# Feed-forward matmul moved to a three-part bf16 split with DMA transposes, with the sign-weight preparation, buffer reuse and step timing reworked around it

A Trainium2 kernel in Tile, reviewed for correctness before it was run.

## The reference

~~~python
import numpy as np
import jax
import jax.numpy as jnp
def _softmax(x, axis=-1):
    return jax.nn.softmax(x, axis=axis)
def _gelu(x):
    return jax.nn.gelu(x, approximate=True)
def _silu(x):
    return jax.nn.silu(x)
def _sigmoid(x):
    return jax.nn.sigmoid(x)
def _layernorm(x, axis=-1, eps=1e-05):
    m = jnp.mean(x, axis=axis, keepdims=True)
    v = jnp.var(x, axis=axis, keepdims=True)
    return (x - m) / jnp.sqrt(v + eps)
def _scatter_add(tgt, idx, src, axis=0):
    return tgt.at[idx].add(src)
def _segment_sum(src, seg, n):
    return jax.ops.segment_sum(src, seg, n)
kernel_name = 'mk_seq_postln_d1_jaxref_r2_810fc7'
def setup_inputs(seed: int=0):
    np.random.seed(seed)
    _w = jnp.asarray
    def _L0_attn_setup():
        import jax, jax.numpy as jnp
        import numpy as np
        NUM_HEADS = 16
        key = jax.random.key(seed)
        kx, kq, kk, kv = jax.random.split(key, 4)
        N, S, D = (2, 2048, 512)
        scale = 1.0 / np.sqrt(D)
        x = jax.random.normal(kx, (N, S, D), dtype=jnp.float32)
        Wq = jax.random.normal(kq, (D, D), dtype=jnp.float32) * scale
        Wk = jax.random.normal(kk, (D, D), dtype=jnp.float32) * scale
        Wv = jax.random.normal(kv, (D, D), dtype=jnp.float32) * scale
        return {'x': x, 'Wq': Wq, 'Wk': Wk, 'Wv': Wv}
    _L0_attn_in = _L0_attn_setup()
    def _L0_ffn_setup():
        import jax, jax.numpy as jnp
        import numpy as np
        MAX_VAL = 100.0
        key = jax.random.key(seed)
        k1, k2, k3 = jax.random.split(key, 3)
        B, S, D_IN, D_OUT = (4, 4096, 512, 512)
        x = jax.random.normal(k1, (B, S, D_IN), dtype=jnp.float32)
        weights = jax.random.normal(k2, (D_OUT, D_IN), dtype=jnp.float32)
        scale = jnp.ones((D_OUT,), dtype=jnp.float32)
        bias = jax.random.normal(k3, (D_OUT,), dtype=jnp.float32)
        return {'x': x, 'weights': weights, 'scale': scale, 'bias': bias}
    _L0_ffn_in = _L0_ffn_setup()
    _d = {'L0_attn_x': _L0_attn_in['x'], 'L0_attn_Wq': _L0_attn_in['Wq'], 'L0_attn_Wk': _L0_attn_in['Wk'], 'L0_attn_Wv': _L0_attn_in['Wv'], 'L0_ffn_weights': _L0_ffn_in['weights'], 'L0_ffn_scale': _L0_ffn_in['scale'], 'L0_ffn_bias': _L0_ffn_in['bias']}
    _x0 = _d['L0_attn_x']
    _d['L0_attn_x'] = jax.random.normal(jax.random.fold_in(jax.random.key(seed), 1), (4, 2048, 512), dtype=_x0.dtype)
    del _x0
    return _d
def reference(L0_attn_x, L0_attn_Wq, L0_attn_Wk, L0_attn_Wv, L0_ffn_weights, L0_ffn_scale, L0_ffn_bias):
    def _L0_attn_ref(x, Wq, Wk, Wv):
        import jax, jax.numpy as jnp
        import numpy as np
        NUM_HEADS = 16
        N, S, D = x.shape
        H = NUM_HEADS
        hd = D // H
        q = (x @ Wq.T).reshape(N, S, H, hd).transpose(0, 2, 1, 3)
        k = (x @ Wk.T).reshape(N, S, H, hd).transpose(0, 2, 1, 3)
        v = (x @ Wv.T).reshape(N, S, H, hd).transpose(0, 2, 1, 3)
        energy = jnp.einsum('nhqd,nhkd->nhqk', q, k)
        attn = jax.nn.softmax(energy / jnp.sqrt(jnp.float32(hd)), axis=3)
        out = jnp.einsum('nhql,nhld->nhqd', attn, v)
        return out.transpose(0, 2, 1, 3).reshape(N, S, D)
    def _L0_ffn_ref(x, weights, scale, bias):
        import jax, jax.numpy as jnp
        import numpy as np
        MAX_VAL = 100.0
        w = (weights >= 0.0).astype(x.dtype) * 2.0 - 1.0
        y = jnp.einsum('bsi,oi->bso', x, w)
        y = y * scale + bias
        y = jnp.clip(y, -MAX_VAL, MAX_VAL)
        return y
    x = L0_attn_x
    x = _layernorm(x + _L0_attn_ref(x, L0_attn_Wq, L0_attn_Wk, L0_attn_Wv), axis=-1)
    x = _layernorm(x + _L0_ffn_ref(x, L0_ffn_weights, L0_ffn_scale, L0_ffn_bias), axis=-1)
    return x
_drawn_inputs = setup_inputs
def setup_inputs(seed=0):
    import zlib
    import numpy as np
    out = dict(_drawn_inputs(seed))
    spreads = {'L0_ffn_scale': (1.0, 0.2)}
    factors = {}
    for name, (base, spread) in spreads.items():
        noise = np.random.default_rng([zlib.crc32(name.encode()), seed]).standard_normal(out[name].shape)
        drawn = base * np.exp(spread * noise) if base else spread * noise
        out[name] = jnp.asarray(drawn.astype(out[name].dtype))
    for name, factor in factors.items():
        out[name] = (out[name] * factor).astype(out[name].dtype)
    return out
~~~

## The kernel before

This version passed the check below.

~~~python
import math
from collections import defaultdict
from contextlib import ExitStack
import concourse.bass as bass
import concourse.tile as tile
from concourse import mybir
from concourse.bass import ds, ts
from concourse.masks import make_identity
from concourse._compat import with_exitstack
F32 = mybir.dt.float32
BF16 = mybir.dt.bfloat16
AF = mybir.ActivationFunctionType
ALU = mybir.AluOpType
AX = mybir.AxisListType
PSUM = bass.MemoryType.PSUM
@with_exitstack
def kernel_body(
    ctx: ExitStack,
    tc: tile.TileContext,
    x: bass.AP,
    wq: bass.AP,
    wk: bass.AP,
    wv: bass.AP,
    w_ffn: bass.AP,
    ffn_scale: bass.AP,
    ffn_bias: bass.AP,
    out: bass.AP,
):
    nc = tc.nc
    B, S, D = x.shape
    P = 128
    H = 16
    HD = D // H
    HG = 4
    NG = H // HG
    DC = D // P
    QB = 512
    NQB = S // QB
    NTQ = QB // P
    NT = S // P
    NKB = S // QB
    EPS = 1e-5
    MAX_VAL = 100.0
    SM_SCALE = 1.0 / math.sqrt(HD)
    STEPS = NQB * NT
    THIRDS = (0, 172, 344, D)
    LEAD = NT + 6
    ctx.enter_context(tc.manual_schedule())
    const = ctx.enter_context(tc.tile_pool(name="const", bufs=1))
    xpool = ctx.enter_context(tc.tile_pool(name="xpool", bufs=2))
    stage = ctx.enter_context(tc.tile_pool(name="stage", bufs=4))
    mpool = ctx.enter_context(tc.tile_pool(name="mpool", bufs=2))
    cpool = ctx.enter_context(tc.tile_pool(name="cpool", bufs=2))
    dram = ctx.enter_context(tc.tile_pool(name="dram", bufs=1, space=bass.MemoryType.DRAM))
    xtpool = ctx.enter_context(tc.tile_pool(name="xtpool", bufs=NQB))
    kpool = ctx.enter_context(tc.tile_pool(name="kpool", bufs=2))
    qpool = ctx.enter_context(tc.tile_pool(name="qpool", bufs=3))
    vpool = ctx.enter_context(tc.tile_pool(name="vpool", bufs=2))
    ppool = ctx.enter_context(tc.tile_pool(name="ppool", bufs=4))
    apool = ctx.enter_context(tc.tile_pool(name="apool", bufs=2))
    work = ctx.enter_context(tc.tile_pool(name="work", bufs=2))
    once = ctx.enter_context(tc.tile_pool(name="once", bufs=1))
    small = ctx.enter_context(tc.tile_pool(name="small", bufs=2))
    psum = ctx.enter_context(tc.tile_pool(name="psum", bufs=1, space=PSUM))
    ps = psum.tile([P, 8, QB], F32, name="ps")
    clock = {"PE": 0.0, "ACT": 0.0, "DVE": 0.0}
    free_at = [0.0] * 8
    form = [None]
    def take():
        i = min(range(8), key=lambda k: free_at[k])
        clock["PE"] = max(clock["PE"], free_at[i])
        free_at[i] = math.inf
        return i
    def runs(shape, us):
        clock["PE"] += us + (0.1 if form[0] != shape else 0.0)
        form[0] = shape
    def spend(engine, us, ready=0.0):
        clock[engine] = max(clock[engine], ready) + us
        return clock[engine]
    def give(i, engine, us):
        free_at[i] = spend(engine, us, clock["PE"] + 0.2) + 0.1
    def cols_of(i, a, b):
        return ps[:, i, : a * b].rearrange("p (a b) -> p a b", a=a)
    ident = const.tile([P, P], F32, name="ident")
    make_identity(nc, ident)
    ones_bf = const.tile([P, P], BF16, name="ones_bf")
    nc.vector.memset(ones_bf, 1.0)
    ones = const.tile([P, HD], F32, name="ones")
    nc.vector.memset(ones, 1.0)
    power = const.tile([P, NTQ], F32, name="power")
    nc.vector.memset(power, -0.5)
    eps_t = const.tile([P, 1], F32, name="eps_t")
    nc.vector.memset(eps_t, EPS)
    split = [const.tile([P, NTQ, HG, HD], BF16, name=f"split{i}") for i in range(2)]
    for t in split:
        nc.gpsimd.memset(t, 0.0)
    def load_weight(w, name):
        if name == "ws":
            raw = xpool.tile([P, DC, D], F32, tag="xg", name="raw_ws")
        else:
            raw = ppool.tile([P, DC, D], F32, tag="p", name=f"raw_{name}")
        rows = w.rearrange("(c p) i -> p c i", p=P)
        for cols in [slice(0, D)] if name in ("wv", "ws") else [ts(ic, P) for ic in range(DC)]:
            nc.scalar.dma_start(out=raw[:, :, cols], in_=rows[:, :, cols])
        return raw
    wT = {}
    def transpose_weight(name, ic):
        if ic == 0:
            wT[name] = const.tile([P, DC, D], F32, name=f"{name}T")
        i = take()
        pt = cols_of(i, DC, P)
        for oc in range(DC):
            nc.tensor.transpose(pt[:, oc, :], raws[name][:, oc, ts(ic, P)], ident)
        runs("full", 0.44)
        nc.scalar.copy(wT[name][:, ic, :].rearrange("p (c o) -> p c o", c=DC), pt)
        give(i, "ACT", 0.6)
    def sign_weights():
        ws = raws["ws"]
        nc.gpsimd.tensor_scalar(ws, ws, 0.0, 2.0, ALU.is_ge, ALU.mult)
        for oc in range(DC):
            nc.gpsimd.tensor_scalar(
                ws[:, oc, :], ws[:, oc, :], 1.0, scale_t[:, oc : oc + 1], ALU.subtract, ALU.mult
            )
    raws = {n: load_weight(w, n) for n, w in (("wk", wk), ("wq", wq))}
    scale_t = const.tile([P, DC], F32, name="scale_t")
    bias_bc = const.tile([P, D], F32, name="bias_bc")
    def load_rest():
        for n, w in (("wv", wv), ("ws", w_ffn)):
            raws[n] = load_weight(w, n)
        nc.sync.dma_start(out=scale_t, in_=ffn_scale.rearrange("(c p) -> p c", p=P))
        nc.sync.dma_start(out=bias_bc, in_=ffn_bias.partition_broadcast(P))
    xT = {}
    xin = {}
    res = {}
    xg = {}
    xc = {}
    kT = {}
    qT = {}
    vv = {}
    negm = {}
    parts = {}
    acc = {}
    last_p = {}
    outs = {}
    rec = {}
    sums_of = {}
    coming = [(b, g, j) for b in range(B) for g in range(NQB) for j in range(NTQ)]
    def load_x():
        if coming:
            b, g, j = coming.pop(0)
            xin[b, g, j] = stage.tile([P, D], F32, tag="xs", name="xs")
            nc.sync.dma_start(out=xin[b, g, j], in_=x[b, ds(g * QB + j * P, P), :])
    def transpose_x(b, g, j):
        if j == 0:
            xT[b, g] = xtpool.tile([P, DC, QB], F32, tag="xT", name=f"xT_{b}_{g}")
        xs = xin.pop((b, g, j))
        i = take()
        pt = cols_of(i, DC, P)
        for c in range(DC):
            nc.tensor.transpose(pt[:, c, :], xs[:, ts(c, P)], ident)
        runs("full", 0.44)
        nc.scalar.copy(xT[b, g][:, :, ts(j, P)], pt)
        give(i, "ACT", 0.6)
        load_x()
    def piece(lhs, rhs, dst):
        i = take()
        pp = ps[:, i, :P]
        for c in range(DC):
            nc.tensor.matmul(
                pp, lhsT=lhs(c), rhs=rhs(c), start=(c == 0), stop=(c == DC - 1)
            )
        runs("full", 0.89)
        nc.scalar.copy(dst, pp)
        give(i, "ACT", 0.27)
    def tokens(n, t):
        return lambda c: xT[n // NG, t // NTQ][:, c, ts(t % NTQ, P)]
    def weights(name, n):
        return lambda c: wT[name][:, c, ts(n % NG, P)]
    def project_k(n, t):
        if n not in kT:
            kT[n] = kpool.tile([P, S], F32, tag="kT", name="kT")
        piece(weights("wk", n), tokens(n, t), kT[n][:, ts(t, P)])
    def project_q(n, t):
        qb, j = divmod(t, NTQ)
        if (n, qb) not in qT:
            qT[n, qb] = qpool.tile([P, QB], F32, tag="qT", name="qT")
        piece(weights("wq", n), tokens(n, t), qT[n, qb][:, ts(j, P)])
    def project_v(n, t):
        if n not in vv:
            vv[n] = vpool.tile([P, NT, P], F32, tag="vv", name="vv")
        piece(tokens(n, t), weights("wv", n), vv[n][:, t, :])
    def max_unit(n, qb, u, between):
        qc, kb = divmod(u, NKB)
        if u == 0:
            parts[n, qb] = small.tile([P, NTQ, HG, NKB], F32, tag="part", name="part")
        part = parts[n, qb]
        if n == qb == 0:
            kb, qc = divmod(u, NTQ)
        banks = [take() for _ in range(HG)]
        for h in range(HG):
            rows = slice(h * HD, (h + 1) * HD)
            nc.tensor.matmul(
                ps[:, banks[h], :], lhsT=qT[n, qb][rows, ts(qc, P)],
                rhs=kT[n][rows, ts(kb, QB)], start=True, stop=True,
            )
        runs("rows", 0.86)
        def row_max(h, src):
            nc.vector.tensor_reduce(
                part[:, qc, h : h + 1, kb], src, AX.X, ALU.max, negate=True
            )
        for h in range(HG - 1):
            row_max(h, ps[:, banks[h], :])
            give(banks[h], "DVE", 0.6)
            if h == 0 and between is not None:
                max_parts(*between, banks[h])
                give(banks[h], "DVE", 1.25)
        moved = mpool.tile([P, QB], F32, tag="moved", name="moved")
        nc.scalar.copy(moved, ps[:, banks[-1], :])
        give(banks[-1], "ACT", 0.6)
        def later():
            row_max(HG - 1, moved)
            spend("DVE", 0.6, clock["ACT"])
        return later
    def max_parts(n, qb, i):
        part = parts.pop((n, qb))
        nm = cols_of(i, NTQ, HG)
        sp = split[qb % 2]
        nc.vector.tensor_reduce(nm, part, AX.X, ALU.min)
        nc.vector.tensor_copy(sp[:, :, :, 0], nm)
        nc.vector.tensor_tensor(nm, nm, sp[:, :, :, 0], ALU.subtract)
        nc.vector.tensor_copy(sp[:, :, :, 1], nm)
        nc.vector.tensor_tensor(sp[:, :, :, 2], nm, sp[:, :, :, 1], ALU.subtract)
        negm[n, qb] = small.tile([P, QB], BF16, tag="negm", name="negm")
        nc.sync.dma_start_transpose(
            out=negm[n, qb].rearrange("p (t q) -> p t q", t=NTQ),
            in_=sp.rearrange("p t h d -> p (t h d)"),
        )
    def is_last(n, qb):
        return n == B * NG - 1 and qb == NQB - 1
    def scores(n, qb, kc):
        banks = [take() for _ in range(HG)]
        for h in range(HG):
            rows = slice(h * HD, (h + 1) * HD)
            nc.tensor.matmul(
                ps[:, banks[h], :], lhsT=ones_bf[rows, :], rhs=negm[n, qb][rows, :],
                start=True, stop=False,
            )
        for h in range(HG):
            rows = slice(h * HD, (h + 1) * HD)
            nc.tensor.matmul(
                ps[:, banks[h], :], lhsT=kT[n][rows, ts(kc, P)], rhs=qT[n, qb][rows, :],
                start=False, stop=True,
            )
        runs("rows", 1.08)
        p = ppool.tile([P, HG, QB], F32, tag="p", name="p")
        for h in range(HG):
            nc.scalar.activation(p[:, h, :], ps[:, banks[h], :], AF.Exp, scale=SM_SCALE)
            give(banks[h], "ACT", 0.49)
        return p
    def weighted(pair):
        b = take()
        pb = ps[:, b, :]
        for i, (n, qb, kc, p) in enumerate(pair):
            for h in range(HG):
                cols = slice(h * HD, (h + 1) * HD)
                nc.tensor.matmul(
                    pb[cols, :], lhsT=vv[n][:, kc, cols], rhs=p[:, h, :],
                    start=(i == 0), stop=(i == 1),
                )
        runs("cols", 1.75)
        n, qb, kc, _ = pair[0]
        if is_last(n, qb) and kc >= NT // 2:
            last_sums(pair)
        if kc == 0:
            outs[n, qb] = once.tile([P, QB], F32, tag="oT", name="oT", bufs=2)
            nc.vector.tensor_copy(outs[n, qb], pb)
        else:
            nc.vector.tensor_tensor(outs[n, qb], pb, outs[n, qb], ALU.add)
        give(b, "DVE", 0.6)
    def add_up(n, qb, kc, p, before):
        if kc == 1:
            acc[n, qb] = apool.tile([P, HG, QB], F32, tag="acc", name="acc")
        if 0 < kc < (NT // 2 if is_last(n, qb) else NT - 1):
            a = acc[n, qb]
            nc.gpsimd.tensor_tensor(a, before if kc == 1 else a, p, ALU.add)
        if kc == NT - 1:
            last_p[n, qb] = p
    def ones_times(b, p, start, stop):
        for h in range(HG):
            nc.tensor.matmul(
                ps[h * HD : (h + 1) * HD, b, :], lhsT=ones, rhs=p[:, h, :],
                start=start, stop=stop,
            )
        runs("cols", 0.86)
    sums = []
    def last_sums(pair):
        for n, qb, kc, p in pair:
            if kc == NT // 2:
                sums.append(take())
            ones_times(sums[0], p, kc == NT // 2, kc == NT - 1)
            if kc == NT - 3:
                ones_times(sums[0], acc.pop((n, qb)), False, False)
    def denominators(n, qb):
        if is_last(n, qb):
            b = sums[0]
        else:
            b = take()
            ones_times(b, last_p.pop((n, qb)), True, False)
            ones_times(b, acc.pop((n, qb)), False, True)
        dT = once.tile([P, QB], F32, tag="dT", name="dT")
        nc.scalar.copy(dT, ps[:, b, :])
        give(b, "ACT", 0.6)
        acc[n, qb] = dT
        if not is_last(n, qb):
            columns_of_sums(n, qb)
            at(step[0] + 2, reciprocals, n, qb)
    def turn_back(src):
        i = take()
        pt = cols_of(i, NTQ, P)
        for t in range(NTQ):
            nc.tensor.transpose(pt[:, t, :], src[:, ts(t, P)], ident)
        runs("full", 0.44)
        return i, pt.rearrange("p t (h r) -> p t h r", h=HG)
    def columns_of_sums(n, qb):
        dT = acc.pop((n, qb))
        rows = dram.tile([HG, QB], F32, tag="sums", name="sums", bufs=2)
        nc.sync.dma_start(out=rows, in_=dT.rearrange("(h r) q -> h r q", h=HG)[:, 0, :])
        sums_of[n, qb] = small.tile([P, HG * NTQ], F32, tag="sums", name="sums")
        with nc.allow_non_contiguous_dma(reason="2048 single sums"):
            nc.sync.dma_start(
                out=sums_of[n, qb], in_=rows.rearrange("h (t p) -> p (h t)", p=P)
            )
    def reciprocals(n, qb):
        rec[n, qb] = small.tile([P, NTQ, HG, 1], F32, tag="rec", name="rec")
        if is_last(n, qb):
            i, pd = turn_back(acc.pop((n, qb)))
            nc.vector.reciprocal(rec[n, qb], pd[:, :, :, 0:1])
            give(i, "DVE", 0.3)
        else:
            by_head = sums_of.pop((n, qb)).rearrange("p (h t) -> p t h", h=HG)
            nc.vector.reciprocal(rec[n, qb][:, :, :, 0], by_head)
    def load_columns(n, qb):
        b, g = divmod(n, NG)
        if n == B * NG - 1:
            return
        xc[n, qb] = cpool.tile([P, NTQ, P], F32, tag="xc", name="xc")
        nc.sync.dma_start(
            out=xc[n, qb],
            in_=x[b, ds(qb * QB, QB), ts(g, P)].rearrange("(j p) d -> p j d", p=P),
        )
    def add_attention(n, qb):
        b, g = divmod(n, NG)
        i, pt = turn_back(outs.pop((n, qb)))
        by = rec.pop((n, qb)).to_broadcast([P, NTQ, HG, HD])
        nc.vector.tensor_tensor(pt, pt, by, ALU.mult)
        last = n == B * NG - 1
        cols = xg[b, qb][:, :, ts(g, P)] if last else xc.pop((n, qb))
        heads = cols.rearrange("p t (h r) -> p t h r", h=HG)
        nc.vector.tensor_tensor(heads, pt, heads, ALU.add)
        give(i, "DVE", 1.25)
        if last:
            return
        if g == 0:
            res[b, qb] = dram.tile([QB, D], F32, tag=f"res{qb}", name=f"res_{b}_{qb}", bufs=2)
        nc.sync.dma_start(
            out=res[b, qb][:, ts(g, P)].rearrange("(j p) d -> p j d", p=P), in_=cols
        )
    class Finish:
        def __init__(self, b, g):
            self.b, self.g = b, g
            self.mv, self.rs, self.nb, self.nT, self.rows_rs = {}, {}, {}, {}, {}
        def load_last(self):
            rows = ds(self.g * QB, QB)
            t = xtpool.tile([P, NTQ, D], F32, tag="xT", name="xg_last")
            done = slice(0, (NG - 1) * P)
            nc.sync.dma_start(
                out=t[:, :, done],
                in_=res.pop((self.b, self.g))[:, done].rearrange("(j p) d -> p j d", p=P),
            )
            nc.sync.dma_start(
                out=t[:, :, done.stop :],
                in_=x[self.b, rows, done.stop :].rearrange("(j p) d -> p j d", p=P),
            )
            xg[self.b, self.g] = t
        def load(self):
            xg[self.b, self.g] = xpool.tile([P, NTQ, D], F32, tag="xg", name="xg")
            nc.sync.dma_start(
                out=xg[self.b, self.g],
                in_=res.pop((self.b, self.g)).rearrange("(j p) d -> p j d", p=P),
            )
        def row(self, j):
            return xg[self.b, self.g][:, j, :]
        def stats(self, i, j):
            if j == 0:
                self.mv[i] = small.tile([P, NTQ, 2], F32, tag=f"mv{i}", name="mv")
            st = small.tile([P, 6], F32, tag="st", name="st")
            nc.vector.bn_stats(st, self.row(j))
            nc.vector.bn_aggr(self.mv[i][:, j, :], st)
            spend("DVE", 0.85)
        def rstd(self, i, a=0, z=NTQ):
            ve = small.tile([P, z - a], F32, tag=f"ve{z - a}", name="ve")
            nc.scalar.activation(ve, self.mv[i][:, a:z, 1], AF.Identity, bias=eps_t)
            rs = small.tile([P, z - a], F32, tag=f"rs{i}{z - a}", name="rs", bufs=4 // (z - a) + 1)
            nc.gpsimd.tensor_tensor(rs, ve, power[:, a:z], ALU.pow)
            for j in range(a, z):
                self.rs[i, j] = rs[:, j - a : j - a + 1]
            self.rows_rs[i, a] = rs
        def shift(self, i, a=0, z=NTQ):
            neg = small.tile([P, z - a], F32, tag=f"neg{z - a}", name="neg")
            nc.scalar.activation(neg, self.rows_rs.pop((i, a)), AF.Identity, scale=-1.0)
            nb = small.tile([P, z - a], F32, tag=f"nb{i}{z - a}", name="nb", bufs=4 // (z - a) + 1)
            for j in range(a, z):
                self.nb[i, j] = nb[:, j - a : j - a + 1]
                nc.scalar.activation(
                    self.nb[i, j], self.mv[i][:, j, 0:1], AF.Identity,
                    scale=neg[:, j - a : j - a + 1],
                )
            spend("ACT", 0.25 + 0.2 * (z - a))
        def norm(self, i, j):
            nc.scalar.activation(
                self.row(j), self.row(j), AF.Identity,
                bias=self.nb[i, j], scale=self.rs[i, j],
            )
            spend("ACT", 0.8)
        def turn(self, j):
            i = take()
            pt = cols_of(i, DC, P)
            for c in range(DC):
                nc.tensor.transpose(pt[:, c, :], self.row(j)[:, ts(c, P)], ident)
            runs("full", 0.44)
            self.nT[j] = work.tile([P, DC, P], F32, tag="nT", name="nT", bufs=4)
            nc.scalar.copy(self.nT[j], pt)
            give(i, "ACT", 0.6)
        def ffn(self, j, third):
            cols = slice(0, D) if third is None else slice(THIRDS[third], THIRDS[third + 1])
            i = take()
            py = ps[:, i, : cols.stop - cols.start]
            for c in range(DC):
                nc.tensor.matmul(
                    py, lhsT=self.nT[j][:, c, :], rhs=wT["ws"][:, c, cols],
                    start=(c == 0), stop=(c == DC - 1),
                )
            runs("full", 6.8e-3 * (cols.stop - cols.start))
            nc.vector.tensor_tensor(py, py, bias_bc[:, cols], ALU.add)
            nc.vector.tensor_scalar(py, py, MAX_VAL, -MAX_VAL, ALU.min, ALU.max)
            dst = self.row(j)[:, cols]
            nc.vector.tensor_tensor(dst, dst, py, ALU.add)
            give(i, "DVE", 0.5 + 3.1e-3 * (cols.stop - cols.start))
        def store_tile(self, j):
            nc.sync.dma_start(
                out=out[self.b, ds(self.g * QB + j * P, P), :], in_=self.row(j)
            )
        def store(self):
            nc.sync.dma_start(
                out=out[self.b, ds(self.g * QB, QB), :].rearrange("(j p) d -> p j d", p=P),
                in_=xg.pop((self.b, self.g)),
            )
    N = B * NG
    total = N * STEPS
    ahead = {}
    behind = defaultdict(list)
    tasks = {"col": [], "small": [], "big": []}
    def at(step, f, *args):
        behind[step].append(lambda: f(*args))
    def task(kind, first, last, f, *args, after=None, gap=1):
        tasks[kind].append((last, first, len(tasks[kind]), f, args, after, gap))
        return kind, len(tasks[kind]) - 1
    def finish(b, qb, a, every, w, lag):
        f = Finish(b, qb)
        at(a, f.load)
        for j in range(NTQ):
            at(a + 2 + j, f.stats, 1, j)
        at(a + 6, f.rstd, 1)
        at(a + 7 + lag, f.shift, 1)
        for j in range(NTQ):
            t = a + 8 + lag + every * j
            at(t, f.norm, 1, j)
            turned = task("small", t + 1, t + 3, f.turn, j)
            for k in range(3):
                task("big", t + 2, t + w, f.ffn, j, k, after=turned)
            at(t + w, f.stats, 2, j)
        e = a + 9 + lag + every * (NTQ - 1) + w
        at(e, f.rstd, 2)
        at(e + 1 + lag, f.shift, 2)
        for j in range(NTQ):
            at(e + 2 + lag + j, f.norm, 2, j)
        at(e + 5 + lag, f.store)
    def finish_last(qb, last):
        f = Finish(B - 1, qb)
        at(last - 9, f.load_last)
        a = last + 7
        late = qb == NQB - 2
        for j in range(NTQ):
            at(a + j // 2, f.stats, 1, j)
        at(a + 2, f.rstd, 1)
        at(a + 4, f.shift, 1)
        ffns = []
        for j in range(NTQ):
            t = a + 5 + (j if late else 2 * j)
            by = t + 6
            at(t, f.norm, 1, j)
            if late:
                by = total + (-1, 1, 4, 5)[j]
            turned = task("small", t + 1, t + 3, f.turn, j, after=ffns[j - 2] if j > 1 else None)
            for k in [None] if late else range(3):
                ffn = task("big", by if late else t + 2, by, f.ffn, j, k, after=turned)
            ffns.append(ffn)
            at(by + late, f.stats, 2, j)
        e = total + 7 if late else a + 18
        at(e, f.rstd, 2)
        at(e + 2, f.shift, 2)
        for j in range(NTQ):
            at(e + 3 + j, f.norm, 2, j)
        at(e + 7, f.store)
    def finish_end(qb, last):
        f = Finish(B - 1, qb)
        at(last - 9, f.load_last)
        for j in range(NTQ + 1):
            if j < NTQ:
                at(total + 3, f.stats, 1, j)
                at(total + 3, f.rstd, 1, j, j + 1)
            if j:
                at(total + 3, f.shift, 1, j - 1, j)
                at(total + 3, f.norm, 1, j - 1)
        for j in range(NTQ):
            t = total + (6, 6, 7, 8)[j]
            turned = task("small", t, t, f.turn, j)
            t = total + 7 + j
            task("big", t, t, f.ffn, j, None, after=turned)
            at(t, f.stats, 2, j)
            at(t, f.rstd, 2, j, j + 1)
            at(t + 1, f.shift, 2, j, j + 1)
            at(t + 1, f.norm, 2, j)
            at(t + 1, f.store_tile, j)
    turned = {}
    start = -LEAD - 5
    for ic in range(DC):
        task("small", -10, -2, transpose_weight, "wv", ic)
        task("small", 4, 60, transpose_weight, "ws", ic)
    at(-LEAD - 2, load_rest)
    at(-8, sign_weights)
    for n in range(N):
        b, g = divmod(n, NG)
        s0 = n * STEPS
        ready = [s0 - STEPS + 1] * NQB
        for i in range(NQB):
            if g:
                break
            first = start if n == 0 else s0 - STEPS + (2, 10, 20, 31)[i]
            last = -LEAD + NTQ * i - (2 if i else 6) if n == 0 else first + (12, 12, 11, 8)[i]
            for j in range(NTQ):
                turned[b, i, j] = task("small", first, last, transpose_x, b, i, j)
            ready[i] = first
        for t in range(NT):
            i, j = divmod(t, NTQ)
            free = s0 - STEPS + 1 if n else start
            task("big", max(free, ready[i]), s0 - LEAD - 1 + i * (1 if n else NTQ),
                 project_k, n, t, after=turned[b, i, j])
            last = s0 + NT * i - LEAD + NTQ * j - 1
            if n == 0 and i == 0:
                last = -LEAD - 1 + j
            if g == NG - 1:
                last = min(last, s0 + (0, 9, 19, 30)[i])
            task("big", max(s0 + NT * (i - 2), start), last, project_q, n, t,
                 after=turned[b, i, j])
            last = s0 + t
            if g == NG - 1:
                last = min(last, s0 + (0, 9, 19, 30)[i])
            task("big", max(s0 - STEPS + 2, ready[i], -6), last, project_v, n, t,
                 after=turned[b, i, j])
        for qb in range(NQB):
            first = s0 + NT * qb
            last = first + NT - 1
            ahead[first - 5] = n, qb
            at(last + 2, load_columns, n, qb)
            w = 0 if n == N - 1 else 6
            d = last + 2 if is_last(n, qb) else last + 3
            t = task("col", d, d + w, denominators, n, qb)
            if is_last(n, qb):
                t = task("small", d + 1, d + 1, reciprocals, n, qb, after=t)
                task("small", d + 2, d + 2, add_attention, n, qb, after=t)
            else:
                task("small", d + 3, d + 4 + w, add_attention, n, qb, after=t, gap=3)
            if g == NG - 1:
                if b < B - 1:
                    every = 13 if b < B - 2 else 11
                    finish(b, qb, (b + 1) * NG * STEPS + qb * (5 * every - 1), every, every, 3)
                else:
                    (finish_end if is_last(n, qb) else finish_last)(qb, last)
    def on_vector(t):
        return t[3].__name__ == "ffn"
    def plan(quota=None):
        gone = {kind: set() for kind in tasks}
        done, steps, used = {}, defaultdict(list), defaultdict(int)
        def may(kind, s):
            some = (t for t in tasks[kind] if t[1] <= s and t[2] not in gone[kind])
            return [t for t in some if t[5] is None or done.get(t[5], s) + t[6] <= s]
        s = start
        while any(len(gone[kind]) < len(tasks[kind]) for kind in tasks):
            middle = 0 <= s < total
            soon = s + 2 if 0 <= s + 1 < total else s + 1
            group, at_n = divmod(s, STEPS)
            if not middle:
                most = {"col": 1, "small": 1, "big": 1}
            elif s % 2:
                most = {"small": 1, "big": 2}
            else:
                most = {"col": 1}
            heavy = s in ahead
            for kind in most:
                some = sorted(may(kind, s))
                must = [t for t in some if t[0] < soon]
                can = [t for t in some if t[0] >= soon]
                k = most[kind]
                if kind == "small" and middle and len(some) > 3:
                    k = 2
                if kind == "big" and s < 0 and len(some) > 1 and some[1][0] <= s + 4:
                    k = 2
                if kind == "big" and middle:
                    if quota is not None and not heavy:
                        k = max(1, min(k, -(-quota[group] * (at_n + 1) // STEPS) - used[group]))
                    thirds = [t for t in can if on_vector(t)]
                    can = [t for t in can if not on_vector(t)]
                    if thirds and not can:
                        can = thirds[:1]
                    elif thirds and k == 2 and not heavy and not any(map(on_vector, must)):
                        can = thirds[:1] + can
                picked = must + can[: max(0, k - len(must))]
                for t in sorted(picked, key=lambda t: not on_vector(t)):
                    gone[kind].add(t[2])
                    done[kind, t[2]] = s
                    steps[s].append(t)
                    used[group] += kind == "big"
                    heavy = heavy or t[3] is add_attention
            s += 1
        return steps, used
    for _ in range(4):
        load_x()
    for name in ("wk", "wq"):
        for ic in range(DC):
            transpose_weight(name, ic)
    _, used = plan()
    chosen, _ = plan(used)
    held = []
    before = None
    s = start
    step = [start]
    while s <= max(*chosen, *behind):
        step[0] = s
        now = None
        if 0 <= s < total:
            n, at_n = divmod(s, STEPS)
            qb, kc = divmod(at_n, NT)
            now = (n, qb, kc, scores(n, qb, kc))
        fillers = chosen[s]
        if s < 0:
            for t in fillers:
                t[3](*t[4])
        later = None
        if 0 <= s + LEAD < total:
            n, at_n = divmod(s + LEAD, STEPS)
            later = max_unit(n, *divmod(at_n, NT), ahead.get(s))
        elif s in ahead:
            i = take()
            max_parts(*ahead[s], i)
            give(i, "DVE", 1.25)
        if s == total:
            weighted(held)
            held = []
        if s >= 0:
            for t in fillers:
                t[3](*t[4])
        if s % 2 == 0 and held:
            weighted(held)
            held = []
        if later is not None:
            later()
        if now is not None:
            add_up(*now, before)
            before = now[3]
            held.append(now)
        for f in behind[s]:
            f()
        s += 1
_INS = [
    "L0_attn_x",
    "L0_attn_Wq",
    "L0_attn_Wk",
    "L0_attn_Wv",
    "L0_ffn_weights",
    "L0_ffn_scale",
    "L0_ffn_bias",
]
_OUTS = [((4, 2048, 512), "float32")]
def kernel(**inputs):
    import numpy as _np
    import concourse.bacc as _bacc
    import concourse.tile as _tile
    from concourse import mybir as _mybir
    from concourse.bass_utils import run_bass_kernel_spmd as _run
    nc = _bacc.Bacc("TRN2", target_bir_lowering=False, num_devices=1)
    arrays, args = {}, []
    for name in _INS:
        a = _np.ascontiguousarray(inputs[name])
        arrays[f"in_{name}_dram"] = a
        args.append(nc.dram_tensor(f"in_{name}_dram", a.shape, _mybir.dt.from_np(a.dtype), kind="ExternalInput").ap())
    for i, (shape, dtype) in enumerate(_OUTS):
        dt = _mybir.dt.from_np(_np.dtype(dtype))
        args.append(nc.dram_tensor(f"out_{i}_dram", shape, dt, kind="ExternalOutput").ap())
    with _tile.TileContext(nc) as tc:
        kernel_body(tc, *args)
    r = _run(nc, [arrays], core_ids=[0])
    got = tuple(r.results[0][f"out_{i}_dram"] for i in range(len(_OUTS)))
    return got[0]
~~~

## The change

The feed-forward product of most row tiles now runs in bf16 without losing fp32 accuracy. Each normalised row is split into high, middle and low bf16 parts, all twelve 128-column blocks are transposed by one DMA, and they are multiplied by exact ±1 bf16 weights with the per-channel scale applied afterwards. The last two row groups keep the fp32 path with pre-scaled weights. Staging depth, the denominator tile and the transposed-row buffers are folded into other storage to make space for the new tiles.

~~~diff
--- before.py
+++ after.py
@@ -47,9 +47,9 @@
     LEAD = NT + 6
     ctx.enter_context(tc.manual_schedule())
     const = ctx.enter_context(tc.tile_pool(name="const", bufs=1))
     xpool = ctx.enter_context(tc.tile_pool(name="xpool", bufs=2))
-    stage = ctx.enter_context(tc.tile_pool(name="stage", bufs=4))
+    stage = ctx.enter_context(tc.tile_pool(name="stage", bufs=3))
     mpool = ctx.enter_context(tc.tile_pool(name="mpool", bufs=2))
     cpool = ctx.enter_context(tc.tile_pool(name="cpool", bufs=2))
     dram = ctx.enter_context(tc.tile_pool(name="dram", bufs=1, space=bass.MemoryType.DRAM))
     xtpool = ctx.enter_context(tc.tile_pool(name="xtpool", bufs=NQB))
@@ -113,22 +113,24 @@
             nc.tensor.transpose(pt[:, oc, :], raws[name][:, oc, ts(ic, P)], ident)
         runs("full", 0.44)
         nc.scalar.copy(wT[name][:, ic, :].rearrange("p (c o) -> p c o", c=DC), pt)
         give(i, "ACT", 0.6)
-    def sign_weights():
-        ws = raws["ws"]
-        nc.gpsimd.tensor_scalar(ws, ws, 0.0, 2.0, ALU.is_ge, ALU.mult)
-        for oc in range(DC):
-            nc.gpsimd.tensor_scalar(
-                ws[:, oc, :], ws[:, oc, :], 1.0, scale_t[:, oc : oc + 1], ALU.subtract, ALU.mult
-            )
+    def sign_weights(ic, k):
+        w = wT["ws"][:, ic, :]
+        if k == 0:
+            nc.vector.tensor_scalar(w, w, 0.0, 2.0, ALU.is_ge, ALU.mult)
+        elif k == 1:
+            nc.vector.tensor_scalar(ws_bf[:, ic, :], w, 1.0, None, ALU.subtract)
+        else:
+            nc.vector.tensor_tensor(w, ws_bf[:, ic, :], scale_bc, ALU.mult)
     raws = {n: load_weight(w, n) for n, w in (("wk", wk), ("wq", wq))}
-    scale_t = const.tile([P, DC], F32, name="scale_t")
+    ws_bf = const.tile([P, DC, D], BF16, name="ws_bf")
+    scale_bc = const.tile([P, D], F32, name="scale_bc")
     bias_bc = const.tile([P, D], F32, name="bias_bc")
     def load_rest():
         for n, w in (("wv", wv), ("ws", w_ffn)):
             raws[n] = load_weight(w, n)
-        nc.sync.dma_start(out=scale_t, in_=ffn_scale.rearrange("(c p) -> p c", p=P))
+        nc.sync.dma_start(out=scale_bc, in_=ffn_scale.partition_broadcast(P))
         nc.sync.dma_start(out=bias_bc, in_=ffn_bias.partition_broadcast(P))
     xT = {}
     xin = {}
     res = {}
@@ -305,10 +307,14 @@
             b = sums[0]
         else:
             b = take()
             ones_times(b, last_p.pop((n, qb)), True, False)
-            ones_times(b, acc.pop((n, qb)), False, True)
-        dT = once.tile([P, QB], F32, tag="dT", name="dT")
+            whole = acc.pop((n, qb))
+            ones_times(b, whole, False, True)
+        if is_last(n, qb):
+            dT = mpool.tile([P, QB], F32, tag="moved", name="dT")
+        else:
+            dT = whole[:, 0, :]
         nc.scalar.copy(dT, ps[:, b, :])
         give(b, "ACT", 0.6)
         acc[n, qb] = dT
         if not is_last(n, qb):
@@ -368,8 +374,9 @@
     class Finish:
         def __init__(self, b, g):
             self.b, self.g = b, g
             self.mv, self.rs, self.nb, self.nT, self.rows_rs = {}, {}, {}, {}, {}
+            self.parts, self.left, self.room = {}, {}, None
         def load_last(self):
             rows = ds(self.g * QB, QB)
             t = xtpool.tile([P, NTQ, D], F32, tag="xT", name="xg_last")
             done = slice(0, (NG - 1) * P)
@@ -421,27 +428,60 @@
                 self.row(j), self.row(j), AF.Identity,
                 bias=self.nb[i, j], scale=self.rs[i, j],
             )
             spend("ACT", 0.8)
+        def part_high(self, j):
+            self.parts[j] = work.tile([P, 3, D], BF16, tag="parts", name="parts")
+            nc.scalar.copy(self.parts[j][:, 0, :], self.row(j))
+            spend("ACT", 0.6)
+        def less_high(self, j):
+            self.left[j] = work.tile([P, D], F32, tag="left", name="left")
+            nc.vector.tensor_tensor(
+                self.left[j], self.row(j), self.parts[j][:, 0, :], ALU.subtract
+            )
+            spend("DVE", 0.6)
+        def part_middle(self, j):
+            nc.scalar.copy(self.parts[j][:, 1, :], self.left[j])
+            spend("ACT", 0.6)
+        def part_low(self, j):
+            parts = self.parts.pop(j)
+            nc.vector.tensor_tensor(
+                parts[:, 2, :], self.left.pop(j), parts[:, 1, :], ALU.subtract
+            )
+            spend("DVE", 0.6)
+            if self.room is None:
+                self.nT[j] = work.tile([P, 3 * DC, P], BF16, tag="nT", name="nT")
+            else:
+                self.nT[j] = self.room[j]
+            nc.sync.dma_start_transpose(
+                out=self.nT[j], in_=parts.rearrange("p k d -> p (k d)")
+            )
         def turn(self, j):
+            if j == 0:
+                self.room = xpool.tile([P, NTQ, D], F32, tag="xg", name="nT_last")
             i = take()
             pt = cols_of(i, DC, P)
             for c in range(DC):
                 nc.tensor.transpose(pt[:, c, :], self.row(j)[:, ts(c, P)], ident)
             runs("full", 0.44)
-            self.nT[j] = work.tile([P, DC, P], F32, tag="nT", name="nT", bufs=4)
+            self.nT[j] = self.room[:, j, :].rearrange("p (c q) -> p c q", c=DC)
             nc.scalar.copy(self.nT[j], pt)
             give(i, "ACT", 0.6)
         def ffn(self, j, third):
             cols = slice(0, D) if third is None else slice(THIRDS[third], THIRDS[third + 1])
+            w = wT["ws"] if third is None else ws_bf
+            blocks = DC if third is None else 3 * DC
             i = take()
             py = ps[:, i, : cols.stop - cols.start]
-            for c in range(DC):
+            for c in range(blocks):
                 nc.tensor.matmul(
-                    py, lhsT=self.nT[j][:, c, :], rhs=wT["ws"][:, c, cols],
-                    start=(c == 0), stop=(c == DC - 1),
+                    py, lhsT=self.nT[j][:, c, :], rhs=w[:, c % DC, cols],
+                    start=(c == 0), stop=(c == blocks - 1),
                 )
-            runs("full", 6.8e-3 * (cols.stop - cols.start))
+            runs("full", (6.8e-3 if third is None else 5.0e-3) * (cols.stop - cols.start))
+            if third is not None:
+                nc.vector.tensor_tensor(py, py, scale_bc[:, cols], ALU.mult)
+                spend("DVE", 0.35, clock["PE"] + 0.2)
             nc.vector.tensor_tensor(py, py, bias_bc[:, cols], ALU.add)
             nc.vector.tensor_scalar(py, py, MAX_VAL, -MAX_VAL, ALU.min, ALU.max)
             dst = self.row(j)[:, cols]
             nc.vector.tensor_tensor(dst, dst, py, ALU.add)
@@ -464,50 +504,70 @@
         behind[step].append(lambda: f(*args))
     def task(kind, first, last, f, *args, after=None, gap=1):
         tasks[kind].append((last, first, len(tasks[kind]), f, args, after, gap))
         return kind, len(tasks[kind]) - 1
+    def parted(f, t, j):
+        at(t, f.norm, 1, j)
+        at(t, f.part_high, j)
+        at(t + 1, f.less_high, j)
+        at(t + 2, f.part_middle, j)
+        at(t + 3, f.part_low, j)
+        return t + 5
     def finish(b, qb, a, every, w, lag):
         f = Finish(b, qb)
         at(a, f.load)
         for j in range(NTQ):
             at(a + 2 + j, f.stats, 1, j)
         at(a + 6, f.rstd, 1)
         at(a + 7 + lag, f.shift, 1)
         for j in range(NTQ):
-            t = a + 8 + lag + every * j
-            at(t, f.norm, 1, j)
-            turned = task("small", t + 1, t + 3, f.turn, j)
+            t = parted(f, a + 8 + lag + every * j, j)
+            by = t + w - 2
             for k in range(3):
-                task("big", t + 2, t + w, f.ffn, j, k, after=turned)
-            at(t + w, f.stats, 2, j)
-        e = a + 9 + lag + every * (NTQ - 1) + w
+                task("big", t, by, f.ffn, j, k)
+            at(by, f.stats, 2, j)
+        e = by + 1
         at(e, f.rstd, 2)
         at(e + 1 + lag, f.shift, 2)
         for j in range(NTQ):
             at(e + 2 + lag + j, f.norm, 2, j)
         at(e + 5 + lag, f.store)
+    rooms = []
+    def make_rooms():
+        for pool, shape, tag in ((kpool, [P, S], "kT"), (vpool, [P, NT, P], "vv")):
+            t = pool.tile(shape, F32, tag=tag, name="room")
+            t = (t if tag == "kT" else t.rearrange("p t d -> p (t d)")).bitcast(BF16)
+            for i in range(2):
+                rooms.append(
+                    t[:, i * 3 * D : (i + 1) * 3 * D].rearrange("p (k q) -> p k q", q=P)
+                )
     def finish_last(qb, last):
         f = Finish(B - 1, qb)
         at(last - 9, f.load_last)
         a = last + 7
         late = qb == NQB - 2
+        if not late:
+            f.room = rooms
+        if qb == 0:
+            at(a, make_rooms)
         for j in range(NTQ):
             at(a + j // 2, f.stats, 1, j)
         at(a + 2, f.rstd, 1)
         at(a + 4, f.shift, 1)
-        ffns = []
         for j in range(NTQ):
-            t = a + 5 + (j if late else 2 * j)
-            by = t + 6
-            at(t, f.norm, 1, j)
             if late:
+                t = a + 5 + j
+                at(t, f.norm, 1, j)
                 by = total + (-1, 1, 4, 5)[j]
-            turned = task("small", t + 1, t + 3, f.turn, j, after=ffns[j - 2] if j > 1 else None)
-            for k in [None] if late else range(3):
-                ffn = task("big", by if late else t + 2, by, f.ffn, j, k, after=turned)
-            ffns.append(ffn)
+                ready = task("small", t + 1, t + 3, f.turn, j)
+                task("big", by, by, f.ffn, j, None, after=ready)
+            else:
+                t = parted(f, a + 5 + 2 * j, j)
+                by = t + 4
+                for k in range(3):
+                    task("big", t, by, f.ffn, j, k)
             at(by + late, f.stats, 2, j)
-        e = total + 7 if late else a + 18
+        e = total + 7 if late else by + 1
         at(e, f.rstd, 2)
         at(e + 2, f.shift, 2)
         for j in range(NTQ):
             at(e + 3 + j, f.norm, 2, j)
@@ -537,9 +597,11 @@
     for ic in range(DC):
         task("small", -10, -2, transpose_weight, "wv", ic)
         task("small", 4, 60, transpose_weight, "ws", ic)
     at(-LEAD - 2, load_rest)
-    at(-8, sign_weights)
+    for ic in range(DC):
+        for k in range(3):
+            at(80 + 6 * ic + 2 * k, sign_weights, ic, k)
     for n in range(N):
         b, g = divmod(n, NG)
         s0 = n * STEPS
         ready = [s0 - STEPS + 1] * NQB
@@ -583,9 +645,9 @@
                 task("small", d + 3, d + 4 + w, add_attention, n, qb, after=t, gap=3)
             if g == NG - 1:
                 if b < B - 1:
                     every = 13 if b < B - 2 else 11
-                    finish(b, qb, (b + 1) * NG * STEPS + qb * (5 * every - 1), every, every, 3)
+                    finish(b, qb, (b + 1) * NG * STEPS + qb * (5 * every - 1) - 3, every, every, 3)
                 else:
                     (finish_end if is_last(n, qb) else finish_last)(qb, last)
     def on_vector(t):
         return t[3].__name__ == "ffn"
@@ -633,9 +695,9 @@
                     used[group] += kind == "big"
                     heavy = heavy or t[3] is add_attention
             s += 1
         return steps, used
-    for _ in range(4):
+    for _ in range(3):
         load_x()
     for name in ("wk", "wq"):
         for ic in range(DC):
             transpose_weight(name, ic)
~~~

## The check

The check is the build for the chip, then a run in the instruction-level simulator with its race detector on. The run must end, and the outputs must be finite and agree with the reference within bounds. The ways it can end:

A. it passes
B. a data race: two accesses to the same memory (SBUF, PSUM or DRAM) that nothing orders, a PSUM bank conflict among them
C. a semaphore race: a wait that different increments can meet, or an increment or clear that is not ordered with a wait and can change what the wait sees
D. deadlock or hang: instructions wait on each other for ever, whether the build finds the cycle, the simulator stops, or the run times out
E. NaN or inf turns up in an output or on the way
F. wrong values: finite, but they differ from the reference by more than the check allows
G. a read of memory that was never written or still holds another tile's data, or an access out of bounds
H. the build refuses the kernel: no space, an operand or instruction that the hardware rules do not allow, or a check of the builder such as low-precision accumulation
I. the chip stops the program with an error

## The review, before the run

**SBUF space (least trusted).** All pools stay open to the end, so bytes per partition add up over tags times `bufs`.

- 8192-byte slots, unchanged by the diff: four `wT`, two `xg`, four `xT`, two `kT`, two `vv`, four `p`, two `acc`. That is 20 slots, 163,840 bytes.
- 2048-byte slots before: stage 4, moved 2, xc 2, qT 3, bias 1, nT 4, oT 2, dT 1. That is 19 slots, 38,912 bytes.
- Small items: `ident`, `ones_bf`, `ones`, `split`, `part`, `negm` and the statistics tiles, about 7 KB.
- Total before: about 209.9 KB (205 KiB). The Trainium skill's SBUF page gives about 208 KiB usable on trn2 (224 KiB less 16 KiB of descriptor scratch). The old kernel fits with about 3 KiB to spare.

The change saves 2048 in `stage` and 2048 for `dT`. It adds `ws_bf` (4096) and `scale_bc` (2048).

The `work` pool is still opened with `bufs=2`, and the three new tags give no `bufs` of their own:
- `parts` is 3072 × 2.
- `left` is 2048 × 2.
- `nT` is 3072 × 2.

That is 16,384 bytes where the old `nT` took 8,192. The net growth is about 10.2 KB.

The large items alone now sum to 163,840 + 32,768 + 4,096 + 12,288 = 212,992, exactly 208 KiB. The 7 KB of small tiles come on top, giving about 215 KiB. With single buffers in `work` the total would be about 207 KiB. With two it is over unless the allocator offers more than the documented figure.

**Sign weights.** `transpose_weight("ws", ic)` must run by step 60, and `sign_weights` starts at step 80 and ends at 102. The first feed-forward matmul comes near step 269. `ws_bf` holds exact ±1, and `wT["ws"]` becomes sign times `scale_bc` along the output axis. Safe.

**Split and transpose.** Block `k*DC + c` of `nT` pairs with `w[:, c % DC, cols]`, which matches the flattening `p k d -> p (k d)`. Three bf16 parts recover about 24 bits. Scale, then bias, then clip follows the reference. All transposing DMAs are issued from `nc.sync`, so only one transpose stream exists.

**Order within a row.** `part_low` runs behind step t0+3 and `ffn` starts at t0+5, so `nT[j]` exists. Thirds finish by `by`, including the odd-step rule (`soon = s + 2`). Fillers run before `behind[s]`, so `stats(2, j)` sees the finished row.

**Slots reused in flight.**
- `nT[j]` is allocated at a+14+13j and last read by a+27+13j. Its slot is wanted again at a+40+13j. Safe, and also at spacing 11.
- `parts` in `finish_last` is wanted again four steps later, while its DMA is issued after three. Safe.
- `xg`: loads are 64 (or 54) steps apart and a store comes 75 (or 67) steps after its load. Two slots suffice. The two `nT_last` rooms come at about 1021 and 1030, after the last store at 994.
- `rooms`: the `kT` and `vv` slots of n=14 are idle after step 960 and are first written at 990. The qb=0 thirds end by 1002, and qb=1 writes from 1006. Two rooms use 3072 of 4096 bf16 elements.
- `dT = whole[:, 0, :]` is overwritten only after the ones matmuls have read it, because the copy needs their PSUM result. Its slot is wanted nearly a block later. Safe.
- `stage` with three slots: transposes pop in load order, and three loads are primed. Safe.

**PSUM.** `ffn` takes one bank, accumulates 12 matmuls with one `start`, and gives the bank back after the vector work. Only one PSUM input appears per vector instruction. Safe.

**API.** `tensor_scalar(..., 1.0, None, ALU.subtract)` and `.bitcast(BF16)` on a tile are new forms here and carry a small build risk.

No ordering, value or hang fault survives. The space count is the suspicion that no line of code closes.

Chances: A 0.31, B 0.02, C 0.01, D 0.03, E 0.01, F 0.02, G 0.02, H 0.57, I 0.01.

Forecast: H

## The result

The version was refused by the build.

~~~text
ValueError: Not enough space for pool "once" with 4 kb per partition, max_allocated=0 in MemoryType.SB. There was 0.90625 kb per partition left
  Pool allocated at kernel.py:62
  line 773, in kernel: kernel_body(tc, *args)
~~~

## The repair

A later version passed the same check. Against the failing version:

~~~diff
--- before.py
+++ after.py
@@ -58,7 +58,7 @@
     vpool = ctx.enter_context(tc.tile_pool(name="vpool", bufs=2))
     ppool = ctx.enter_context(tc.tile_pool(name="ppool", bufs=4))
     apool = ctx.enter_context(tc.tile_pool(name="apool", bufs=2))
-    work = ctx.enter_context(tc.tile_pool(name="work", bufs=2))
+    work = ctx.enter_context(tc.tile_pool(name="work", bufs=1))
     once = ctx.enter_context(tc.tile_pool(name="once", bufs=1))
     small = ctx.enter_context(tc.tile_pool(name="small", bufs=2))
     psum = ctx.enter_context(tc.tile_pool(name="psum", bufs=1, space=PSUM))
@@ -505,13 +505,13 @@
     def task(kind, first, last, f, *args, after=None, gap=1):
         tasks[kind].append((last, first, len(tasks[kind]), f, args, after, gap))
         return kind, len(tasks[kind]) - 1
-    def parted(f, t, j):
+    def parted(f, t, j, soon=0):
         at(t, f.norm, 1, j)
         at(t, f.part_high, j)
         at(t + 1, f.less_high, j)
-        at(t + 2, f.part_middle, j)
-        at(t + 3, f.part_low, j)
-        return t + 5
+        at(t + 2 - soon, f.part_middle, j)
+        at(t + 3 - soon, f.part_low, j)
+        return t + 5 - soon
     def finish(b, qb, a, every, w, lag):
         f = Finish(b, qb)
         at(a, f.load)
@@ -561,7 +561,7 @@
                 ready = task("small", t + 1, t + 3, f.turn, j)
                 task("big", by, by, f.ffn, j, None, after=ready)
             else:
-                t = parted(f, a + 5 + 2 * j, j)
+                t = parted(f, a + 5 + 3 * j, j, 1)
                 by = t + 4
                 for k in range(3):
                     task("big", t, by, f.ffn, j, k)
~~~

## Which parts matter

Each of these was run through the same check:

- only the part of the repair at lines 61 to 61 (from `work = ctx.enter_context(tc.tile_pool(name="work", bufs=2))`) of the failing version: deadlocked ("DeadlockException: Deadlock detected! / Tile parts_38469 (needed by I-38470, InstTensorCopy from kernel.py::434) is waiting for a slot of tag 'parts' (without tag= or offset=, a tile's tag is its name) of pool 'work' (bufs=1); all of that tag's slots are held by parts_38406. / If the tiles on a line above must be live at the same time, raise bufs= for their tag or give some of them another tag.")
- only the part of the repair at lines 508 to 508 (from `def parted(f, t, j):`) of the failing version: was refused by the build, as before
- the repair without its part at lines 61 to 61 (from `work = ctx.enter_context(tc.tile_pool(name="work", bufs=2))`) of the failing version: was refused by the build, as before
- the repair without its part at lines 512 to 514 (from `at(t + 2, f.part_middle, j)`) of the failing version: passed the check
- the repair without its part at lines 564 to 564 (from `t = parted(f, a + 5 + 2 * j, j)`) of the failing version: deadlocked ("DeadlockException: Deadlock detected! / Tile parts_38469 (needed by I-38470, InstTensorCopy from kernel.py::434) is waiting for a slot of tag 'parts' (without tag= or offset=, a tile's tag is its name) of pool 'work' (bufs=1); all of that tag's slots are held by parts_38406. / If the tiles on a line above must be live at the same time, raise bufs= for their tag or give some of them another tag.")

## Why

The fault is a lack of SBUF space: the `work` pool keeps two slots for each of three tags, of which `parts` and `left` are new and `nT` is changed. It is still opened with `bufs=2`, and the change puts three tiles in it without a `bufs` of their own.

- `work.tile([P, 3, D], BF16, tag="parts", ...)` takes 3,072 bytes per partition.
- `work.tile([P, D], F32, tag="left", ...)` takes 2,048.
- `work.tile([P, 3 * DC, P], BF16, tag="nT", ...)` takes 3,072.

Two slots of each make 16,384 bytes. The old `nT` took 8,192. The change also adds `ws_bf` (4,096) and `scale_bc` (2,048). It saves 2,048 in `stage`, 2,048 for `dT` and 32 (16 rounded up) for `scale_t`. The net growth is 10,208 bytes.

The message can be rebuilt from the pools opened before `once`, in bytes per partition, with the smallest tiles rounded up to 32 bytes:

| Pool | Bytes |
|---|---|
| `const` | 43,968 |
| `xpool` | 16,384 |
| `stage` | 6,144 |
| `mpool` | 4,096 |
| `cpool` | 4,096 |
| `xtpool` | 32,768 |
| `kpool` | 16,384 |
| `qpool` | 6,144 |
| `vpool` | 16,384 |
| `ppool` | 32,768 |
| `apool` | 16,384 |
| `work` | 16,384 |

The sum is 211,904. The 928 bytes (0.90625 kb) reported as left bring it to 212,832, which is 160 short of 208 KiB. What holds those 160 bytes is not settled. `once` now has only `oT` with `bufs=2`, which is the "4 kb" asked for. It is 3,168 bytes short, and `small` had still to come.

`once` is only where the space ran out. By the same count the version before had about 7,000 bytes left after `once`.

**The repair.** `work` with `bufs=1` frees 8,192 bytes. That leaves 928 + 8,192 − 4,096 = 5,024 bytes for `small`. The repair without this line was refused as before, and the run with this line alone got past the refusal. It is a real cure, because the tiles then fit.

Alone it exposes a second limit, and that run deadlocked on tag `parts`. In `finish_last` for qb 0 and 1, rows start two steps apart: `parted(f, a + 5 + 2 * j, j)`. Let row j start at step t. In code order:

1. `part_high(j)` writes its tile at t.
2. `part_middle(j)` and then `part_high(j + 1)` stand at t+2.
3. `part_low(j)` and its transposing DMA stand at t+3.

The holder is row j's tile. The waiter is row j+1's first write, `nc.scalar.copy(self.parts[j][:, 0, :], self.row(j))`. It asks for the only slot before the code reaches the holder's last uses. The message names no row. This is the only place where the step numbers make two `parts` tiles live at once, because in `finish` rows start 13 or 11 steps apart.

The changed call `parted(f, a + 5 + 3 * j, j, 1)` cures that. Without it the repair deadlocked again. With three steps, `part_high(j + 1)` falls on t+3. Row j's `part_low` stands at t+2 with `soon=1`; without the edits at 512 to 514 it stands at t+3, where it was put on the list first.

The edits at 512 to 514, which use `soon`, are not needed to pass: the repair without them passed. The signature at 508 is needed because the new call passes a fourth argument and the edits at 512 to 514 read `soon`. Keeping two steps together with `soon=1` was not run. Nor was another way to find the space.

## On a chip

The build stops before anything reaches a chip, so no harm could be observed there. The limit is the chip's memory less a reserve: the Trainium skill's SBUF page gives 224 KiB active per partition on trn2, with 16 KiB of that reserved for DMA descriptors. What tiles placed over that reserve would do is not shown.

## The review in hindsight

The review named both the cause and the letter. The deciding step was to multiply the pool's default by its three tags ("The `work` pool is still opened with `bufs=2`, and the three new tags give no `bufs` of their own") and then to add up every open pool against 208 KiB. Its total of about 215 KiB agrees with the tool, which ran out while placing `once` with `small` still to come.

Its estimate of about 207 KiB with single buffers also held, since the repair with `bufs=1` builds.

One limit: it did not ask whether the step plan allows that single buffer. Its line "`parts` in `finish_last` is wanted again four steps later, while its DMA is issued after three" is right for two slots. With one slot the tile is wanted after two steps, before that DMA, and the run with only line 61 changed deadlocked there.

The doubt about `tensor_scalar(..., 1.0, None, ALU.subtract)` and `.bitcast(BF16)` was unneeded. Both forms stand in the version that passed.

## What to carry to other kernels

When a change adds tiles to a pool, multiply each new or changed tag by its `bufs` (the pool's default where it gives none) and add up all pools open at the same time against the usable partition size. The pool named in the refusal may only be the one being placed when the space ran out. Before lowering `bufs` to make room, place each tile's first write and last use in code order. Where the next first write comes before the last use, one slot can deadlock, as it did here under `manual_schedule`; spacing the trips further apart cured it in this kernel.
